# Moving the residual base write of `out` from `deliver` into the expert phase

A Trainium2 kernel in raw Bass, reviewed for correctness before it was run.

## The reference

~~~python
import numpy as np
import jax
import jax.numpy as jnp
def _softmax(x, axis=-1):
    return jax.nn.softmax(x, axis=axis)
def _gelu(x):
    return jax.nn.gelu(x, approximate=True)
def _silu(x):
    return jax.nn.silu(x)
def _sigmoid(x):
    return jax.nn.sigmoid(x)
def _layernorm(x, axis=-1, eps=1e-05):
    m = jnp.mean(x, axis=axis, keepdims=True)
    v = jnp.var(x, axis=axis, keepdims=True)
    return (x - m) / jnp.sqrt(v + eps)
def _scatter_add(tgt, idx, src, axis=0):
    return tgt.at[idx].add(src)
def _segment_sum(src, seg, n):
    return jax.ops.segment_sum(src, seg, n)
kernel_name = 'mk_gps_d1_gnn_r8_5834b6'
def setup_inputs(seed: int=0):
    np.random.seed(seed)
    _w = jnp.asarray
    def _rec_inputs():
        import jax
        import jax.numpy as jnp
        _gk = jax.random.key(seed)
        x = -0.0001074 + 0.9999 * jax.random.normal(jax.random.fold_in(_gk, 1), (6250, 256), jnp.float32)
        _s = jax.random.randint(jax.random.fold_in(_gk, 2), (50000,), 0, 6250, jnp.int32)
        _d = jax.random.randint(jax.random.fold_in(_gk, 3), (50000,), 0, 6250, jnp.int32)
        _loop = jnp.arange(6250, dtype=jnp.int32)
        src = jnp.concatenate([_s, _d, _loop])
        dst = jnp.concatenate([_d, _s, _loop])
        _o = jnp.argsort(dst, stable=True)
        src = src[_o]
        dst = dst[_o]
        return (x, src, dst)
    x, src, dst = _rec_inputs()
    def _L0_gnn_setup():
        import jax, jax.numpy as jnp
        import numpy as np
        N_ENT = 6250
        N_EDGE = 62500
        D = 256
        H1, C1 = (8, 64)
        NEG_SLOPE = 0.2
        LN_EPS = 1e-05
        def _gat_conv(x, edge_index, W, att_src, att_dst, bias, heads, out_ch, concat):
            n = x.shape[0]
            loops = jnp.arange(n)
            src = jnp.concatenate([edge_index[0], loops])
            dst = jnp.concatenate([edge_index[1], loops])
            h = (x @ W).reshape(n, heads, out_ch)
            a_src = jnp.sum(h * att_src[None], axis=-1)
            a_dst = jnp.sum(h * att_dst[None], axis=-1)
            e = jax.nn.leaky_relu(a_src[src] + a_dst[dst], NEG_SLOPE)
            m = jax.lax.stop_gradient(jax.ops.segment_max(e, dst, num_segments=n))
            p = jnp.exp(e - m[dst])
            denom = jax.ops.segment_sum(p, dst, num_segments=n)
            alpha = p / denom[dst]
            out = jax.ops.segment_sum(h[src] * alpha[..., None], dst, num_segments=n)
            out = out.reshape(n, heads * out_ch) if concat else out.mean(axis=1)
            return out + bias
        key = jax.random.key(seed)
        ks = jax.random.split(key, 12)
        s = 0.05
        return {'edge_index': jax.random.randint(ks[0], (2, N_EDGE), 0, N_ENT), 'x': jax.random.normal(ks[1], (N_ENT, D), dtype=jnp.float32), 'ln_w': jnp.ones((D,), jnp.float32), 'ln_b': jnp.zeros((D,), jnp.float32), 'W1': jax.random.normal(ks[2], (D, H1 * C1), dtype=jnp.float32) * s, 'att_src1': jax.random.normal(ks[3], (H1, C1), dtype=jnp.float32) * s, 'att_dst1': jax.random.normal(ks[4], (H1, C1), dtype=jnp.float32) * s, 'b1': jnp.zeros((H1 * C1,), jnp.float32), 'W2': jax.random.normal(ks[5], (H1 * C1, D), dtype=jnp.float32) * s, 'att_src2': jax.random.normal(ks[6], (1, D), dtype=jnp.float32) * s, 'att_dst2': jax.random.normal(ks[7], (1, D), dtype=jnp.float32) * s, 'b2': jnp.zeros((D,), jnp.float32)}
    _L0_gnn_all = _L0_gnn_setup()
    _L0_gnn_in = {k: v for k, v in _L0_gnn_all.items() if k in ('ln_w', 'ln_b', 'W1', 'att_src1', 'att_dst1', 'b1', 'W2', 'att_src2', 'att_dst2', 'b2')}
    del _L0_gnn_all
    def _L0_mix_setup():
        import jax, jax.numpy as jnp
        import numpy as np
        DIM = 256
        HEADS = 4
        DIM_HEAD = 32
        NUM_MEM = 4
        HIDDEN = HEADS * DIM_HEAD
        SCALE = DIM_HEAD ** (-0.5)
        def rmsnorm(x, g):
            n = jnp.linalg.norm(x, axis=-1, keepdims=True)
            return x / jnp.maximum(n, 1e-12) * g * x.shape[-1] ** 0.5
        key = jax.random.key(seed)
        ks = jax.random.split(key, 8)
        B, N = (4, 2048)
        return {'x': jax.random.normal(ks[0], (B, N, DIM), jnp.float32), 't': jax.random.normal(ks[1], (B,), jnp.float32), 'w_qkv': jax.random.normal(ks[2], (DIM, 3 * HIDDEN), jnp.float32) * 0.02, 'mem_kv': jax.random.normal(ks[3], (2, HEADS, DIM_HEAD, NUM_MEM), jnp.float32), 'w_out': jax.random.normal(ks[4], (HIDDEN, DIM), jnp.float32) * 0.02, 'b_out': jnp.zeros((DIM,), jnp.float32), 'g_out': jnp.ones((DIM,), jnp.float32), 'g_pre': jnp.ones((DIM,), jnp.float32)}
    _L0_mix_all = _L0_mix_setup()
    _L0_mix_in = {k: v for k, v in _L0_mix_all.items() if k in ('t', 'w_qkv', 'mem_kv', 'w_out', 'b_out', 'g_out', 'g_pre')}
    del _L0_mix_all
    def _L0_ffn_setup():
        import math
        import jax, jax.numpy as jnp
        import numpy as np
        CAPACITY_FACTOR = 1.25
        key = jax.random.key(seed)
        ks = jax.random.split(key, 5)
        B, L, D, F, E = (8, 1024, 256, 1024, 8)
        h = jax.random.normal(ks[0], (B, L, D), dtype=jnp.float32)
        gate_w = jax.random.normal(ks[1], (D, E), dtype=jnp.float32) * 0.02
        gate_b = jnp.zeros((E,), dtype=jnp.float32)
        w1 = jax.random.normal(ks[2], (E, D, F), dtype=jnp.float32) * (1.0 / math.sqrt(D))
        b1 = jnp.zeros((E, F), dtype=jnp.float32)
        w2 = jax.random.normal(ks[3], (E, F, D), dtype=jnp.float32) * (1.0 / math.sqrt(F))
        b2 = jnp.zeros((E, D), dtype=jnp.float32)
        return {'h': h, 'gate_w': gate_w, 'gate_b': gate_b, 'w1': w1, 'b1': b1, 'w2': w2, 'b2': b2}
    _L0_ffn_all = _L0_ffn_setup()
    _L0_ffn_in = {k: v for k, v in _L0_ffn_all.items() if k in ('gate_w', 'gate_b', 'w1', 'b1', 'w2', 'b2')}
    del _L0_ffn_all
    return {'x': x, 'src': src, 'dst': dst, 'L0_gnn_ln_w': _L0_gnn_in['ln_w'], 'L0_gnn_ln_b': _L0_gnn_in['ln_b'], 'L0_gnn_W1': _L0_gnn_in['W1'], 'L0_gnn_att_src1': _L0_gnn_in['att_src1'], 'L0_gnn_att_dst1': _L0_gnn_in['att_dst1'], 'L0_gnn_b1': _L0_gnn_in['b1'], 'L0_gnn_W2': _L0_gnn_in['W2'], 'L0_gnn_att_src2': _L0_gnn_in['att_src2'], 'L0_gnn_att_dst2': _L0_gnn_in['att_dst2'], 'L0_gnn_b2': _L0_gnn_in['b2'], 'L0_mix_t': _L0_mix_in['t'], 'L0_mix_w_qkv': _L0_mix_in['w_qkv'], 'L0_mix_mem_kv': _L0_mix_in['mem_kv'], 'L0_mix_w_out': _L0_mix_in['w_out'], 'L0_mix_b_out': _L0_mix_in['b_out'], 'L0_mix_g_out': _L0_mix_in['g_out'], 'L0_mix_g_pre': _L0_mix_in['g_pre'], 'L0_ffn_gate_w': _L0_ffn_in['gate_w'], 'L0_ffn_gate_b': _L0_ffn_in['gate_b'], 'L0_ffn_w1': _L0_ffn_in['w1'], 'L0_ffn_b1': _L0_ffn_in['b1'], 'L0_ffn_w2': _L0_ffn_in['w2'], 'L0_ffn_b2': _L0_ffn_in['b2']}
def reference(x, src, dst, L0_gnn_ln_w, L0_gnn_ln_b, L0_gnn_W1, L0_gnn_att_src1, L0_gnn_att_dst1, L0_gnn_b1, L0_gnn_W2, L0_gnn_att_src2, L0_gnn_att_dst2, L0_gnn_b2, L0_mix_t, L0_mix_w_qkv, L0_mix_mem_kv, L0_mix_w_out, L0_mix_b_out, L0_mix_g_out, L0_mix_g_pre, L0_ffn_gate_w, L0_ffn_gate_b, L0_ffn_w1, L0_ffn_b1, L0_ffn_w2, L0_ffn_b2):
    import jax
    import jax.numpy as jnp
    def _L0_gnn_ref(edge_index, x, ln_w, ln_b, W1, att_src1, att_dst1, b1, W2, att_src2, att_dst2, b2):
        import jax, jax.numpy as jnp
        import numpy as np
        N_ENT = 6250
        N_EDGE = 62500
        D = 256
        H1, C1 = (8, 64)
        NEG_SLOPE = 0.2
        LN_EPS = 1e-05
        def _gat_conv(x, edge_index, W, att_src, att_dst, bias, heads, out_ch, concat):
            n = x.shape[0]
            loops = jnp.arange(n)
            src = jnp.concatenate([edge_index[0], loops])
            dst = jnp.concatenate([edge_index[1], loops])
            h = (x @ W).reshape(n, heads, out_ch)
            a_src = jnp.sum(h * att_src[None], axis=-1)
            a_dst = jnp.sum(h * att_dst[None], axis=-1)
            e = jax.nn.leaky_relu(a_src[src] + a_dst[dst], NEG_SLOPE)
            m = jax.lax.stop_gradient(jax.ops.segment_max(e, dst, num_segments=n))
            p = jnp.exp(e - m[dst])
            denom = jax.ops.segment_sum(p, dst, num_segments=n)
            alpha = p / denom[dst]
            out = jax.ops.segment_sum(h[src] * alpha[..., None], dst, num_segments=n)
            out = out.reshape(n, heads * out_ch) if concat else out.mean(axis=1)
            return out + bias
        mu = jnp.mean(x, axis=-1, keepdims=True)
        var = jnp.var(x, axis=-1, keepdims=True)
        h = (x - mu) / jnp.sqrt(var + LN_EPS) * ln_w + ln_b
        h = jax.nn.elu(_gat_conv(h, edge_index, W1, att_src1, att_dst1, b1, H1, C1, True))
        return _gat_conv(h, edge_index, W2, att_src2, att_dst2, b2, 1, D, False)
    def _L0_mix_ref(x, t, w_qkv, mem_kv, w_out, b_out, g_out, g_pre):
        import jax, jax.numpy as jnp
        import numpy as np
        DIM = 256
        HEADS = 4
        DIM_HEAD = 32
        NUM_MEM = 4
        HIDDEN = HEADS * DIM_HEAD
        SCALE = DIM_HEAD ** (-0.5)
        def rmsnorm(x, g):
            n = jnp.linalg.norm(x, axis=-1, keepdims=True)
            return x / jnp.maximum(n, 1e-12) * g * x.shape[-1] ** 0.5
        b, n, c = x.shape
        xn = rmsnorm(x, g_pre)
        qkv = xn @ w_qkv
        q, k, v = jnp.split(qkv, 3, axis=-1)
        def to_heads(z):
            return z.reshape(b, n, HEADS, DIM_HEAD).transpose(0, 2, 3, 1)
        q, k, v = map(to_heads, (q, k, v))
        mk = jnp.broadcast_to(mem_kv[0], (b, HEADS, DIM_HEAD, NUM_MEM))
        mv = jnp.broadcast_to(mem_kv[1], (b, HEADS, DIM_HEAD, NUM_MEM))
        k = jnp.concatenate([mk, k], axis=-1)
        v = jnp.concatenate([mv, v], axis=-1)
        q = jax.nn.softmax(q, axis=-2) * SCALE
        k = jax.nn.softmax(k, axis=-1)
        context = jnp.einsum('bhdn,bhen->bhde', k, v)
        out = jnp.einsum('bhde,bhdn->bhen', context, q)
        out = out.transpose(0, 3, 1, 2).reshape(b, n, HIDDEN)
        out = rmsnorm(out @ w_out + b_out, g_out)
        return out + x
    def _L0_ffn_ref(h, gate_w, gate_b, w1, b1, w2, b2):
        import math
        import jax, jax.numpy as jnp
        import numpy as np
        CAPACITY_FACTOR = 1.25
        B, L, D = h.shape
        E = gate_w.shape[1]
        T = B * L
        C = max(1, math.ceil(CAPACITY_FACTOR * T / E))
        x = h.reshape(T, D)
        logits = x @ gate_w + gate_b
        probs = jax.nn.softmax(logits, axis=-1)
        idx = jnp.argmax(probs, axis=-1)
        prb = jnp.take_along_axis(probs, idx[:, None], axis=1)[:, 0]
        one_hot = jax.nn.one_hot(idx, E, dtype=jnp.float32)
        pos = (jnp.cumsum(one_hot, axis=0) * one_hot).sum(-1).astype(jnp.int32) - 1
        kept = pos < C
        pos_safe = jnp.where(kept, pos, C)
        buf = jnp.zeros((E, C, D), dtype=h.dtype).at[idx, pos_safe].set(x, mode='drop')
        hmid = jax.nn.relu(jnp.einsum('ecd,edf->ecf', buf, w1) + b1[:, None, :])
        ybuf = jnp.einsum('ecf,efd->ecd', hmid, w2) + b2[:, None, :]
        pos_g = jnp.minimum(pos, C - 1)
        y_tok = ybuf[idx, pos_g] * (prb * kept)[:, None]
        y = y_tok.reshape(B, L, D)
        y = jnp.nan_to_num(y, nan=0.0, posinf=10000.0, neginf=-10000.0)
        return y
    edge_index = jnp.stack([src, dst])
    xn = _layernorm(x, axis=-1)
    x = x + _L0_gnn_ref(edge_index, xn, L0_gnn_ln_w, L0_gnn_ln_b, L0_gnn_W1, L0_gnn_att_src1, L0_gnn_att_dst1, L0_gnn_b1, L0_gnn_W2, L0_gnn_att_src2, L0_gnn_att_dst2, L0_gnn_b2) + _L0_mix_ref(xn[None], L0_mix_t, L0_mix_w_qkv, L0_mix_mem_kv, L0_mix_w_out, L0_mix_b_out, L0_mix_g_out, L0_mix_g_pre)[0]
    x = x + _L0_ffn_ref(_layernorm(x, axis=-1)[None], L0_ffn_gate_w, L0_ffn_gate_b, L0_ffn_w1, L0_ffn_b1, L0_ffn_w2, L0_ffn_b2)[0]
    return x
_drawn_inputs = setup_inputs
def setup_inputs(seed=0):
    import zlib
    import numpy as np
    out = dict(_drawn_inputs(seed))
    spreads = {'L0_gnn_ln_w': (1.0, 0.6),
     'L0_gnn_ln_b': (0.0, 0.1),
     'L0_gnn_b1': (0.0, 0.1),
     'L0_gnn_b2': (0.0, 0.1),
     'L0_mix_b_out': (0.0, 0.1),
     'L0_mix_g_out': (1.0, 0.2),
     'L0_mix_g_pre': (1.0, 0.6),
     'L0_ffn_gate_b': (0.0, 0.1),
     'L0_ffn_b1': (0.0, 0.8),
     'L0_ffn_b2': (0.0, 0.8)}
    factors = {'L0_gnn_att_src1': 3.736,
     'L0_gnn_att_dst1': 8.0,
     'L0_gnn_att_src2': 8.0,
     'L0_gnn_att_dst2': 8.0,
     'L0_mix_w_qkv': 8.0,
     'L0_mix_mem_kv': 8.0,
     'L0_mix_w_out': 8.0}
    for name, (base, spread) in spreads.items():
        noise = np.random.default_rng([zlib.crc32(name.encode()), seed]).standard_normal(out[name].shape)
        drawn = base * np.exp(spread * noise) if base else spread * noise
        out[name] = jnp.asarray(drawn.astype(out[name].dtype))
    for name, factor in factors.items():
        out[name] = (out[name] * factor).astype(out[name].dtype)
    return out
~~~

## The kernel before

This version passed the check below.

Parts that the change does not touch are left out, as marked.

~~~python
from contextlib import ExitStack
import math
import concourse.bass as bass
from concourse import mybir
F32 = mybir.dt.float32
I32 = mybir.dt.int32
BF16 = mybir.dt.bfloat16
ALU = mybir.AluOpType
ACT = mybir.ActivationFunctionType
X = mybir.AxisListType.X
RMAX = bass.bass_isa.ReduceOp.max
IndexOn = bass.IndirectOffsetOnAxis
P = 128
N, D = 6250, 256
TILES = -(-N // P)
NP = TILES * P
LAST = N - (TILES - 1) * P
E = 106250
GROUP = 2 * P
GROUPS = -(-E // GROUP)
CROSS = TILES - 1
STEPS = GROUPS + CROSS
SLOTS = 2 * GROUPS + CROSS
KT = 4
PG = GROUPS // KT
PAIRED = GROUPS // 2
# ... lines 27 to 29 left out
HALF = 4 * C1 + 4
ROW1 = 2 * HALF
ROW2 = D + 2
SLOPE = 0.2
EPS = 1e-5
SPREAD = 60.0
BIG = 2.0 ** 100
MH, MD, MEM = 4, 32, 4
QK = MH * MD
KCH = -(-N // 512)
EXPERTS, FF = 8, 1024
CAP = -(-5 * N // (4 * EXPERTS))
CT = -(-CAP // P)
ROWX = 2 * D + 4
AT_W, AT_ID = 2 * D, 2 * D + 1
NOBODY = float(1 << 20)
def tiles(eng, first, last, unroll):
    whole = (last - first) // unroll
    if whole > 1:
        with eng.Fori(0, whole) as i:
            for u in range(unroll):
                yield i * unroll + (first + u), (first + u) % unroll
    else:
        whole = 0
    for s in range(first + whole * unroll, last):
        yield s, s % unroll
def turns(eng, first, last, ring):
    whole = (last - first) // ring
    with eng.Fori(0, whole) as i:
        for u in range(ring):
            yield i * ring + (first + u), (first + u) % ring, i + (first + u) // ring
    for s in range(first + whole * ring, last):
        yield s, s % ring, s // ring
def ring4(eng):
# ... lines 64 to 95 left out
def gps_program(nc, x, src, dst, ln_w, ln_b, W1, att_s1, att_d1, b1, W2, att_s2, att_d2, b2,
# ... lines 97 to 99 left out
    with root:
        def dram(name, shape):
            return nc.dram_tensor(name, shape, F32).ap()
# ... lines 103 to 111 left out
        def allocator(stack):
            def sb(name, shape, dt=F32):
                return stack.enter_context(nc.sbuf_tensor(name, shape, dt))
            def sem(name):
                taken.append(nc.alloc_semaphore(name=name))
                return taken[-1]
            return sb, sem
        sb, sem = allocator(root)
        PS = root.enter_context(nc.psum_tensor("PS", [P, 8, 512], F32))
        ident = sb("ident", [P, P])
# ... lines 122 to 125 left out
        SRC = sb("SRC", [P, SLOTS], I32)
        DST = sb("DST", [P, SLOTS])
        TK = sb("TK", [1, STEPS], I32)
# ... lines 129 to 131 left out
        with ExitStack() as mid:
            sb1, _ = allocator(mid)
            W2A = sb1("W2A", [P, F1 // P, ROW2])
            b1c = sb1("b1c", [P, F1 // P])
            b1m = sb1("b1m", [P, F1 // P])
            AD1 = sb1("AD1", [P, TILES, 16])
            dev.update(W2A=W2A, b1c=b1c, b1m=b1m, AD1=AD1)
            front(nc, allocator, dev)
            ADM = sb1("ADM1", [P, TILES, 2 * H1])
            SELF = sb1("SELF1", [P, TILES, H1])
            ACC = sb1("ACC1", [P, TILES, ROW1])
            walk(nc, allocator, dev, LAYER1, table1, AD1, ADM, SELF, ACC)
            between(nc, allocator, dev, ACC, SELF, AD2)
        recycle()
        weights = sb("weights", [P, 8 * FF + 2 * D + 2 * FF // P])
        carve = carver(weights[:, :])
        w1, w2 = carve("w1", [P, 2, 2, FF]), carve("w2", [P, 2, FF // P, D])
        c2, c1 = carve("c2", [P, 2, D]), carve("c1", [P, 2, FF // P])
        dev.update(c1=c1, c2=c2, w1=w1, w2=w2)
        with ExitStack() as tokens:
            sbt, _ = allocator(tokens)
            XR = sbt("XR", [P, TILES, ROWX])
            with ExitStack() as mid:
                sb2, _ = allocator(mid)
                ADM = sb2("ADM2", [P, TILES, 2])
                SELF = sb2("SELF2", [P, TILES, 1])
                ACC = sb2("ACC2", [P, TILES, D + 1])
                walk2(nc, allocator, dev, table2, AD2, ADM, SELF, ACC, XR, weights[:, :])
                weights_in = [sem(f"weights_in{u}") for u in range(2)]
                deliver(nc, allocator, dev, ACC, SELF, XR, weights_in)
        experts(nc, allocator, dev, weights_in)
        return dev
PIECES = (4, 13, 16, 16)
def front(nc, allocator, dev):
    PS, ident, iota_row, ones, mean, rstd, unit, SRC, DST, TK, AD1 = (dev[k] for k in (
        "PS", "ident", "iota_row", "ones", "mean", "rstd", "unit", "SRC", "DST", "TK", "AD1"))
    W2A, b1c, b1m, table1, x, W1, src, dst = (dev[k] for k in ("W2A", "b1c", "b1m", "table1", "x", "W1", "src", "dst"))
    FROM = [sum(PIECES[:p]) for p in range(len(PIECES) + 1)]
    half = HALF + 8
    whole = TILES - 1
    with ExitStack() as st:
        sb, sem = allocator(st)
        xt = sb("xt", [P, TILES, D])
        Y = sb("Y", [P, 4, D])
        YT = sb("YT", [P, 4, 2, P])
        row = sb("row", [P, 4, ROW1])
        WA = sb("WA", [P, 2, ROW1 + 16])
        BA = sb("BA", [P, ROW1 + 16])
        att = sb("att", [P, 2, F1])
        prod = sb("prod", [P, F1])
        lw, lb = sb("lw", [P, 2]), sb("lb", [P, 2])
        lbw = sb("lbw", [P, 2, P])
        bn = sb("bn", [P, TILES, 6])
        va, ta, nmr = (sb(n, [P, TILES]) for n in ("va", "ta", "nmr"))
        tu, tv = sb("tu", [P, TILES]), sb("tv", [P, TILES])
        att2 = sb("att2", [P, 2, D])
        last_i = sb("last_i", [1, 2 * GROUPS], I32)
        tile_i = sb("tile_i", [1, 2 * GROUPS], I32)
        tile_f = sb("tile_f", [1, 2 * GROUPS])
# ... lines 191 to 195 left out
        SE, DE = sb("SE", [PG, KT, GROUP], I32), sb("DE", [PG, KT, GROUP], I32)
        SF, DF = sb("SF", [PG, KT, GROUP]), sb("DF", [PG, KT, GROUP])
        SEV, DEV = sb("SEV", [CROSS, P], I32), sb("DEV", [CROSS, P], I32)
        SFV, DFV = sb("SFV", [CROSS, P]), sb("DFV", [CROSS, P])
# ... lines 200 to 213 left out
        def _(sp):
            def piece(p):
                a, b = FROM[p], min(FROM[p + 1], whole)
                sp.dma_start(xt[:, a:b, :], x[a * P:b * P, :].rearrange("(t p) n -> p t n", p=P)).then_inc(x_in[p], 16)
            piece(0)
# ... lines 219 to 222 left out
            sp.wait_ge(blanked, 1)
            sp.dma_start(xt[0:LAST, whole, :], x[whole * P:N, :]).then_inc(x_in[-1], 16)
            sp.dma_start(W2A[:, :, 1:1 + D], dev["W2"].rearrange("(k p) n -> p k n", p=P)).then_inc(w2_in, 16)
            for j, v in enumerate(("att_s2", "att_d2")):
# ... lines 227 to 237 left out
        def _(pool):
            pool.memset(xt[:, whole, :], 0.0).then_inc(blanked, 1)
            pool.memset(ident[:, :], 0.0).then_inc(zeroed, 1)
            pool.memset(ones[:, :], 1.0).then_inc(consts, 1)
# ... lines 242 to 512 left out
def walk(nc, allocator, dev, layer, table, AD, ADM, SELF, ACC, arena=None):
    PS, ident, iota_row, ones, SRC, DST, TK = (dev[k] for k in (
        "PS", "ident", "iota_row", "ones", "SRC", "DST", "TK"))
    H, W = layer.heads, layer.wide
    tag = f"w{H}_"
    B = 4
    NB = SLOTS // B
    RING = 6
    assert SLOTS % B == 0
    with ExitStack() as st:
        sb, sem = allocator(st)
        place = sb if arena is None else carver(arena)
        G = place(tag + "G", [P, RING, B, layer.row])
        idx = sb(tag + "idx", [P, RING, B], I32)
        S = place(tag + "S", [P, RING, B, P])
        ident16 = sb(tag + "ident16", [P, P], BF16)
        ST = sb(tag + "ST", [P, 2, B, P], BF16)
        parts = sb(tag + "parts", [P, 3, TILES, 2 * H], BF16)
        rest = sb(tag + "rest", [P, TILES, 2 * H])
        Z = sb(tag + "Z", [P, 2, B, H])
        PW = sb(tag + "PW", [P, RING, B, H])
        SW = None if H > 1 else place(tag + "SW", [P, 2, B, P])
# ... lines 535 to 554 left out
        MX = sb("x" + tag + "MX", [P, TILES, H])
        XZ = sb("x" + tag + "Zb", [P, TILES, H])
# ... lines 557 to 561 left out
        XG = place("x" + tag + "Gx", [P, layer.row])
        xidx = sb("x" + tag + "idx", [P, 1], I32)
        XS = place("x" + tag + "Sx", [P, P])
# ... lines 565 to 571 left out
        HALFWAY = TILES - (28 if H > 1 else 20)
# ... lines 573 to 897 left out
def places(eng, first, last, unroll):
    whole = (last - first) // unroll
    if whole > 1:
        with eng.Fori(0, whole) as i:
            for u in range(unroll):
                yield At(i, unroll, first + u)
        first += whole * unroll
    for n in range(first, last):
        yield At(None, unroll, n)
MIX = {"prepare": (2, 0, 1, 3), "keys": (5, TILES, 1, 5), "context": (59, 2 * (TILES // 4), 1, 5), "fold": (88, 0, 1, 5),
# ... lines 908 to 921 left out
def walk2(nc, allocator, dev, table, AD, ADM, SELF, ACC, XR, rings):
# ... lines 923 to 925 left out
    W = D + 1
    B = 4
    NB = SLOTS // B
    RING = 6
    HOT = 3
    PAIRS = MIX["context"][1] + 1
    assert SLOTS % B == 0
    with ExitStack() as st:
        sb, sem = allocator(st)
        place = carver(rings)
        G = place("w1_G", [P, RING, B, ROW2])
        SW = place("w1_SW", [P, 2, B, P])
        S = place("w1_S", [P, HOT, B, P // 2]).bitcast(BF16)
        idx = sb("w1_idx", [P, RING, B], I32)
        ident16 = sb("w1_ident16", [P, P], BF16)
        ST = sb("w1_ST", [P, 2, B, P], BF16)
        parts = sb("w1_parts", [P, 3, TILES, 2], BF16)
        rest = sb("w1_rest", [P, TILES, 2])
        Z = sb("w1_Z", [P, 2, B, 1])
        PW = sb("w1_PW", [P, RING, B, 1])
        fetched = [sem(f"w1_fetched{r}") for r in range(RING)]
        staged, hot, turned, st_ready, spread, z_ready, weighed, scaled, summed, merged, own, ident_ready, split, parts_ready, released = (
            sem("w1_" + n) for n in ("staged", "hot", "turned", "st_ready", "spread", "z_ready", "weighed", "scaled", "summed", "merged",
                                     "logit_own", "ident16_ready", "split", "parts_ready", "released"))
        early = carver(XR[:, :, :].rearrange("p t n -> p (t n)"))
        ext, exta, extc = sb("xw1_ext", [P, 2]), sb("xw1_exta", [P, 2]), sb("xw1_extc", [2, 1])
        ext_turned, ext_most = sem("xw1_ext_turned"), sem("xw1_ext_most")
        MX, XZ = sb("xw1_MX", [P, TILES, 1]), sb("xw1_Zb", [P, TILES, 1])
# ... lines 954 to 957 left out
        XG = early("xw1_Gx", [P, ROW2])
# ... lines 959 to 962 left out
        HALFWAY = TILES - 20
        blank = early("blank", [P, ROWX])
        XA = early("XA", [P, 6, D])
        YA = early("YA", [P, 2, D])
        YTA = early("YTA", [P, 2, 2, P])
        KE = early("KE", [P, N + MEM])
        V = early("V", [P, TILES, QK])
        KX = early("KX", [P, 2, 2 * P])
        EK = early("EK", [P, 2, 2, P])
        WR = early("WR", [P, 2, 3 * QK])
        WKV = early("WKV", [P, 2, 2 * QK])
        WO = early("WO", [P, D])
# ... lines 975 to 978 left out
        YC = sb("YC", [P, D])
        YT = sb("YTC", [P, 2, P])
        WQ = sb("WQ", [P, 2, QK])
        q = sb("q", [P, 2, QK])
        QT = sb("QT", [P, P])
# ... lines 984 to 1004 left out
        def raw(t):
            return XR[:, bass.ds(t, 1), 0:D].rearrange("p a b -> p (a b)")
        def skip(t):
            return XR[:, bass.ds(t, 1), D:2 * D].rearrange("p a b -> p (a b)")
        @block.sync
        def _(sp):
            with nc.allow_non_contiguous_dma(reason="small vectors"):
# ... lines 1012 to 1014 left out
                for h in range(MH):
                    sp.dma_start(V[LAST:LAST + MEM, TILES - 1, h * MD:(h + 1) * MD],
                                 dev["mem_kv"][1, h].rearrange("d m -> m d")).then_inc(mix_in, 16)
            sp.dma_start(WO[:, :], dev["w_out"]).then_inc(mix_in, 16)
            for tile, v in ((bo, "b_out"), (go, "g_out"), (bb2, "b2")):
                sp.dma_start(tile[:, :], dev[v].partition_broadcast(P)).then_inc(mix_in, 16)
            for t in range(TILES):
                if t >= 6:
                    sp.wait_ge(a_y, t - 5)
                rows = P if t < TILES - 1 else LAST
                sp.dma_start(XA[0:rows, t % 6, :], x[t * P:t * P + rows, :]).then_inc(xa_in[t % 6], 16)
            sp.wait_ge(blank_ready, 2)
# ... lines 1027 to 1031 left out
            for c in range(7):
                a, b = 7 * c, min(7 * c + 7, TILES - 1)
                sp.dma_start(XR[:, a:b, 0:D], x[a * P:b * P, :].rearrange("(t p) n -> p t n", p=P)).then_inc(xc_in[c], 16)
            sp.dma_start(XR[0:LAST, TILES - 1, 0:D], x[(TILES - 1) * P:N, :]).then_inc(xc_in[6], 16)
        @block.gpsimd
        def _(pool):
# ... lines 1038 to 1059 left out
        def _(act):
# ... lines 1061 to 1070 left out
            def keys(a):
# ... lines 1072 to 1086 left out
                def keep(t):
                    if t.among(TILES):
                        rows = LAST if t.fixed and t.base == TILES - 1 else P
                        act.wait_ge(a_kv, t.n + 1)
                        act.activation(KE[:, bass.ds(t.n * P, rows)], PS[:, 3, QK:QK + rows], ACT.Copy)
# ... lines 1092 to 1095 left out
            def context(a):
                def exps(g):
                    if g.among(PAIRS):
                        w = LAST + MEM if g.fixed and g.base == PAIRS - 1 else 2 * P
                        if g.fixed and g.base == 0:
                            act.wait_ge(keys_max, 1)
# ... lines 1102 to 1106 left out
                def copy(g):
                    if g.among(PAIRS):
                        rows, j = (LAST + MEM, 1) if g.fixed and g.base == PAIRS - 1 else (P, 2)
                        act.wait_ge(b_turned, g.n + 1)
                        if not g.fixed or g.base > 1:
# ... lines 1112 to 1201 left out
        def _(pe):
# ... lines 1203 to 1264 left out
            def context(a):
                def turn_k(g):
                    if g.among(PAIRS):
# ... lines 1268 to 1270 left out
                        if g.fixed and g.base == PAIRS - 1:
                            last = pe.transpose(PS[0:LAST + MEM, 1, 0:P], KX[:, g.slot(2), 0:LAST + MEM], ident[:, :])
                        else:
                            for j in range(2):
                                last = pe.transpose(PS[:, 1, j * P:(j + 1) * P], KX[:, g.slot(2), j * P:(j + 1) * P], ident[:, :])
                        last.then_inc(b_turned, 1)
                def product(g):
                    if g.among(PAIRS):
                        pe.wait_ge(b_ek, g.n + 1)
                        if g.fixed and g.base == PAIRS - 1:
                            last = pe.matmul(PS[:, 3, 0:P], EK[0:LAST + MEM, g.slot(2), 0, :], V[0:LAST + MEM, TILES - 1, :], start=False, stop=True)
                        else:
                            for j in range(2):
# ... lines 1284 to 1367 left out
        def _(dve):
# ... lines 1369 to 1413 left out
            def prepare(m):
# ... lines 1415 to 1424 left out
                if m == 2:
                    dve.tensor_scalar(go[:, :], go[:, :], 16.0, None, ALU.mult)
                    dve.tensor_scalar(bo[:, :], bo[:, :], 1.0 / MH, None, ALU.mult)
                    dve.memset(XR[:, TILES - 1, 0:D], 0.0)
                    mix_.link(dve.memset(mask[:, :], 0.0))
                    for h in range(MH):
                        dve.memset(mask[h * MD:(h + 1) * MD, h * MD:(h + 1) * MD], 1.0)
                    mix_.link(dve.tensor_reduce(kmx[:, TILES:TILES + 1], KE[:, N:N + MEM], X, ALU.max))
            def keys(a):
                t = a.back(5)
                if t.among(TILES):
                    rows = LAST if t.fixed and t.base == TILES - 1 else P
                    dve.wait_ge(a_copied, t.n + 1)
                    last = dve.tensor_reduce(column(kmx, t.n), KE[:, bass.ds(t.n * P, rows)], X, ALU.max)
# ... lines 1439 to 1569 left out
def between(nc, allocator, dev, ACC, SELF, AD2):
    PS, ident, table1, table2 = (dev[k] for k in ("PS", "ident", "table1", "table2"))
    W2A, b1c, b1m = (dev[k] for k in ("W2A", "b1c", "b1m"))
    FT = F1 // P
    GR = -(-TILES // 4)
    BANKS = 6
    RING = 16
    with ExitStack() as st:
        sb, sem = allocator(st)
        RD = sb("RD", [P, TILES, H1])
        HR = sb("HR", [P, 4, ROW1])
        HP = sb("HP", [P, RING, F1])
        EX = sb("EX", [P, 4, 4 * P])
        ELT = sb("ELT", [P, 2, FT, 4 * P])
# ... lines 1584 to 1751 left out
PARTS = (13, 18, 12, 6)
def deliver(nc, allocator, dev, ACC, SELF, XR, weights_in):
    PS, ident, ones, iota_row, table2, xbuf, out = (dev[k] for k in ("PS", "ident", "ones", "iota_row", "table2", "xbuf", "out"))
    AT = [sum(PARTS[:g]) for g in range(len(PARTS) + 1)]
    LASTG = len(PARTS) - 1
    NOWHERE = float(1 << 20)
    assert AT[-1] == TILES
    with ExitStack() as st:
        sb, sem = allocator(st)
        HR = sb("HR2", [P, 4, ROW2])
        RD = dev["rstd"]
        bn = dev["DST"][:, 0:6 * TILES].rearrange("p (t a) -> p t a", a=6)
        me, r1, va, ta, nm = (sb(n, [P, TILES]) for n in ("me1", "r1_", "va1", "ta1", "nm1"))
        GW = sb("GW", [P, 2, EXPERTS])
        gb = sb("gb", [P, EXPERTS])
        gs = sb("gs", [P, EXPERTS])
        order = sb("order", [P, EXPERTS])
        XT = sb("XT1", [P, 4, 2, P])
        lmax, first, psum_, place, full = (sb(n, [P, TILES]) for n in ("lmax", "first", "psum_", "place", "full"))
        spare = carver(dev["SRC"][:, :].bitcast(F32))
        EXL, CU = spare("EXL", [P, TILES, EXPERTS]), spare("CU", [P, TILES, EXPERTS])
        LG = dev["DST"][:, 6 * TILES:(6 + EXPERTS) * TILES].rearrange("p (t e) -> p t e", e=EXPERTS)
        OH = sb("OH", [P, TILES, EXPERTS], BF16)
        BASE = sb("BASE", [P, len(PARTS), EXPERTS], BF16)
        MORE = sb("MORE", [P, EXPERTS])
        put = sb("put", [P, TILES], I32)
        tri = sb("tri", [P, P], BF16)
        ones16 = sb("ones16", [P, P], BF16)
        lane = sb("lane", [P, 1])
        mine_in = [sem(f"r_mine_in{u}") for u in range(4)]
        summed, x1_ready, own, record = sem("r_summed"), sem("r_x1_ready"), sem("r_own"), sem("r_record")
        to_root, rooted, to_norm, loaded = sem("g_to_root"), sem("g_rooted"), sem("g_to_norm"), sem("g_loaded")
        xn_ready, turned, copied, lg_done, gate_sum = sem("xn_ready"), sem("g_turned"), sem("g_copied"), sem("lg_done"), sem("g_gate_sum")
        shifted, exped, hot, counted, put_ready, consts = (sem("t_" + n) for n in ("shifted", "exped", "hot", "counted", "put", "consts"))
        placed, written = [sem(f"d_placed{r}") for r in range(4)], sem("d_written")
        block = st.enter_context(nc.Block())
        @block.sync
        def _(sp):
            def fetch(t, u):
                sp.dma_start(HR[:, u, :], table2[bass.ds(t * P, P), :]).then_inc(mine_in[u], 16)
            for t in range(4):
                fetch(t, t)
            sp.dma_start(GW[:, :, :], dev["gate_w"].rearrange("(k p) e -> p k e", p=P)).then_inc(loaded, 16)
            sp.dma_start(gb[:, :], dev["gate_b"].partition_broadcast(P)).then_inc(loaded, 16)
            for t, u in tiles(sp, 4, TILES, 4):
                sp.wait_ge(summed, t - 3)
                fetch(t, u)
            with nc.allow_non_contiguous_dma(reason="a bias per partition"):
                load_weights(sp, dev, 0, 0, weights_in[0])
            sp.wait_ge(written, 16 * (len(PARTS) + 1))
        @block.gpsimd
        def _(pool):
            pool.memset(ones16[:, :], 1.0).then_inc(consts, 1)
            pool.affine_select(out=tri[:, :], in_=ones[:, :], compare_op=ALU.is_gt, fill=0.0,
                               base=0, pattern=[[1, P]], channel_multiplier=-1).then_inc(consts, 1)
            pool.iota(lane[:, :], [[0, 1]], base=0, channel_multiplier=1, allow_small_or_imprecise_dtypes=True).then_inc(consts, 1)
            pool.iota(order[:, :], [[-1, EXPERTS]], base=EXPERTS, channel_multiplier=0, allow_small_or_imprecise_dtypes=True).then_inc(consts, 1)
            pool.iota(XR[:, :, AT_ID], [[P, TILES]], base=0, channel_multiplier=1, allow_small_or_imprecise_dtypes=True).then_inc(record, 1)
            pool.memset(XR[:, :, AT_ID + 1:], 0.0).then_inc(record, 1)
            pool.wait_ge(record, 2)
            for g in range(len(PARTS)):
                pool.wait_ge(xn_ready, AT[g + 1])
                pool.wait_ge(put_ready, g + 1)
                for t in range(AT[g], AT[g + 1]):
                    pool.indirect_dma_start(xbuf, IndexOn(ap=put[:, t:t + 1], axis=0), XR[:, t, :], None,
                                            bounds_check=EXPERTS * CAP - 1, oob_is_err=False).then_inc(placed[t % 4], 16)
            for r in range(4):
                pool.wait_ge(placed[r], 16 * len(range(r, TILES, 4)))
        @block.vector
        def _(dve):
            own_ = Chain(dve, own)
            own_.link(dve.tensor_tensor(RD[:, :], ACC[:, :, D], SELF[:, :, 0], ALU.add))
            own_.link(dve.reciprocal(RD[:, :], RD[:, :]))
            def x1(t):
                return XR[:, t, D:2 * D]
            def total(t):
                dve.wait_ge(mine_in[t % 4], 16 * (t // 4) + 16)
                dve.scalar_tensor_tensor(ACC[:, t, 0:D], HR[:, t % 4, 1:D + 1], SELF[:, t, :], ACC[:, t, 0:D], ALU.mult, ALU.add).then_inc(summed, 1)
# ... lines 1830 to 1845 left out
            def choose(g):
                a, b, w = AT[g], AT[g + 1], PARTS[g]
                s = slice(a, b)
                raw = PS[:, 2 + g % 2, 0:w * EXPERTS].rearrange("p (t e) -> p t e", e=EXPERTS)
# ... lines 1850 to 1873 left out
                dve.wait_ge(hot, g + 1)
                if g < LASTG:
                    own_.link(dve.tensor_reduce(MORE[:, :], OH[:, s, :].rearrange("p t e -> p e t"), X, ALU.add))
                    own_.link(dve.tensor_tensor(BASE[:, g + 1, :], BASE[:, g, :], MORE[:, :], ALU.add))
            def assign(g):
                s, w = slice(AT[g], AT[g + 1]), PARTS[g]
                dve.wait_ge(counted, g + 1)
                own_.link(dve.tensor_tensor(CU[:, s, :], PS[:, 4 + g % 2, 0:w * EXPERTS].rearrange("p (t e) -> p t e", e=EXPERTS), OH[:, s, :], ALU.mult))
                own_.link(dve.tensor_reduce(place[:, s], CU[:, s, :], X, ALU.add))
                own_.link(dve.tensor_scalar(full[:, s], place[:, s], float(CAP), NOWHERE, ALU.is_ge, ALU.mult))
                if g == LASTG:
                    own_.link(dve.tensor_scalar(lane[:, :], lane[:, :], float(LAST), NOWHERE, ALU.is_ge, ALU.mult))
                    own_.link(dve.tensor_tensor(full[:, TILES - 1:TILES], full[:, TILES - 1:TILES], lane[:, :], ALU.add))
                own_.link(dve.scalar_tensor_tensor(place[:, s], first[:, s], -float(CAP), place[:, s], ALU.mult, ALU.add))
                dve.wait_ge(exped, g + 1)
                own_.link(dve.tensor_reduce(psum_[:, s], EXL[:, s, :], X, ALU.add))
                own_.link(dve.reciprocal(XR[:, s, AT_W], psum_[:, s]))
                dve.scalar_tensor_tensor(put[:, s], full[:, s], float(EXPERTS * CAP), place[:, s], ALU.add, ALU.add).then_inc(put_ready, 1)
            own_.link(dve.memset(BASE[:, 0, :], 0.0))
            for g in range(len(PARTS)):
                sums(g)
                if g == 0:
                    dve.wait_ge(consts, 4)
                    dve.wait_ge(loaded, 32)
                    dve.wait_ge(gate_sum, 1)
                    own_.link(dve.tensor_scalar(gs[:, :], PS[:, 6, 0:EXPERTS], 0.5, None, ALU.mult))
                choose(g)
                assign(g)
        @block.scalar
        def _(act):
            def norm(t):
                act.activation(XR[:, t, 0:D], XR[:, t, D:2 * D], ACT.Identity, bias=nm[:, t:t + 1], scale=r1[:, t:t + 1]).then_inc(xn_ready, 1)
            def copy(t):
                act.wait_ge(turned, t + 1)
                if t > 3:
                    act.wait_ge(lg_done, t - 3)
                act.activation(XT[:, t % 4, :, :], PS[:, t % 2, 0:2 * P].rearrange("p (k q) -> p k q", k=2), ACT.Copy).then_inc(copied, 1)
            for g in range(len(PARTS)):
                a, b = AT[g], AT[g + 1]
                s = slice(a, b)
                for t in range(a, b):
                    copy(t)
                act.wait_ge(to_root, g + 1)
                act.activation(ta[:, s], ta[:, s], ACT.Sqrt).then_inc(rooted, 1)
                act.wait_ge(to_norm, g + 1)
                for t in range(a, a + 4):
                    norm(t)
                act.wait_ge(shifted, g + 1)
                act.activation(EXL[:, s, :], EXL[:, s, :], ACT.Exp).then_inc(exped, 1)
                for t in range(a + 4, b):
                    norm(t)
                if g < LASTG:
                    act.dma_start(out[a * P:b * P, :].rearrange("(t p) n -> p t n", p=P), XR[:, s, D:2 * D]).then_inc(written, 16)
                else:
                    act.dma_start(out[a * P:(b - 1) * P, :].rearrange("(t p) n -> p t n", p=P), XR[:, a:b - 1, D:2 * D]).then_inc(written, 16)
                    act.dma_start(out[(b - 1) * P:N, :], XR[0:LAST, b - 1, D:2 * D]).then_inc(written, 16)
        @block.tensor
        def _(pe):
            def turn(t):
                pe.wait_ge(x1_ready, t + 1)
                if t > 1:
                    pe.wait_ge(copied, t - 1)
                for k in range(2):
                    last = pe.transpose(PS[:, t % 2, k * P:(k + 1) * P], XR[:, t, D + k * P:D + (k + 1) * P], ident[:, :])
                last.then_inc(turned, 1)
            def product(t, g):
                at = (t - AT[g]) * EXPERTS
                pe.wait_ge(copied, t + 1)
                for k in range(2):
                    last = pe.matmul(PS[:, 2 + g % 2, at:at + EXPERTS], XT[:, t % 4, k, :], GW[:, k, :], start=k == 0, stop=k == 1)
                last.then_inc(lg_done, 1)
            def count(g):
                a, b, w = AT[g], AT[g + 1], PARTS[g]
                pe.wait_ge(hot, g + 1)
                place_ = PS[:, 4 + g % 2, 0:w * EXPERTS]
                pe.matmul(place_, tri[:, :], OH[:, a:b, :].rearrange("p t e -> p (t e)"), start=True, stop=False)
                pe.matmul(place_.rearrange("p (t e) -> p t e", e=EXPERTS), ones16[:, :], one(BASE[:, g, :], 1, w), start=False, stop=False)
                for i in range(w - 1):
                    later = place_[:, (i + 1) * EXPERTS:].rearrange("p (t e) -> p t e", e=EXPERTS)
                    last = pe.matmul(later, ones16[:, :], one(OH[:, a + i, :], 1, w - 1 - i), start=False, stop=i == w - 2)
                last.then_inc(counted, 1)
            pe.wait_ge(loaded, 32)
            for k in range(2):
                last = pe.matmul(PS[:, 6, 0:EXPERTS], ones[:, :], GW[:, k, :], start=k == 0, stop=k == 1)
            last.then_inc(gate_sum, 1)
            pe.wait_ge(consts, 2)
            for g in range(len(PARTS)):
                a, b = AT[g], AT[g + 1]
                for t in range(a, b):
                    turn(t)
                    if t > a:
                        product(t - 1, g)
                product(b - 1, g)
                count(g)
def experts(nc, allocator, dev, weights_in):
    PS, ident, xbuf, out = (dev[k] for k in ("PS", "ident", "xbuf", "out"))
    w1, w2, c1, c2 = (dev[k] for k in ("w1", "w2", "c1", "c2"))
    KF = FF // P
    CH = [(0, 512), (512, CAP - 512)]
    REST = CAP - (CT - 1) * P
    with ExitStack() as st:
        sb, sem = allocator(st)
        XB = sb("XB", [P, 2, CT, ROWX])
        XT = sb("XT", [P, 2, CT * P])
        HT = sb("HT", [P, KF, CAP])
        who = sb("who", [P, 2, CT], I32)
        Y = sb("Ye", [P, 4, D])
        CL = sb("CL", [P, 2, D])
        YX = sb("YX", [P, 2, D])
        number = sb("numb", [P, 2, D], I32)
        finite = sb("fini", [P, 2, D], I32)
        O = sb("Oe", [P, 4, D])
        rows_in = [sem(f"e_rows_in{u}") for u in range(2)]
        first_in = [sem(f"e_first_in{i}") for i in range(4)]
        scattered = [sem(f"e_scattered{r}") for r in range(4)]
        nobody, passed, released = sem("e_nobody"), sem("e_passed"), sem("e_released")
        turned, copied, up, relu, down, own, o_ready = (sem("e_" + n) for n in ("turned", "copied", "up", "relu", "down", "own", "o_ready"))
        y_ready, who_ready = sem("e_y_ready"), sem("e_who_ready")
        block = st.enter_context(nc.Block())
        PER = 6
        def rows_of(j):
            return P if j < CT - 1 else REST
        def later(e, u):
            return (e - (2 if u == 0 else 1)) * 8 + 16
        @block.sync
        def _(sp):
            def load_rows(e, u):
                sp.dma_start(XB[:, u, :, :], xbuf[bass.ds(e * CAP, CT * P), :].rearrange("(j p) n -> p j n", p=P)).then_inc(rows_in[u], 16)
            for i in range(4):
                sp.dma_start(XB[:, 0, 2 * i:2 * i + 2, :],
                             xbuf[2 * i * P:2 * (i + 1) * P, :].rearrange("(j p) n -> p j n", p=P)).then_inc(first_in[i], 16)
            load_rows(1, 1)
            with nc.allow_non_contiguous_dma(reason="a bias per partition"):
                load_weights(sp, dev, 1, 1, weights_in[1])
            for e, u in tiles(sp, 0, EXPERTS - 2, 2):
                sp.wait_ge(o_ready, CT * e + CT)
                load_rows(e + 2, u)
                with nc.allow_non_contiguous_dma(reason="a bias per partition"):
                    load_weights(sp, dev, e + 2, u, weights_in[u])
        @block.tensor
        def _(pe):
            def turn(e, u):
                if not isinstance(e, int) or e > 0:
                    pe.wait_ge(rows_in[u], later(e, u))
                for i in range(4):
                    n = 4 * e + i
                    if isinstance(e, int) and e == 0:
                        pe.wait_ge(first_in[i], 16)
                    if not isinstance(e, int) or n > 1:
                        pe.wait_ge(copied, n - 1)
# ... lines 2024 to 2028 left out
            def widen(e, u):
                pe.wait_ge(copied, 4 * e + 4)
                pe.wait_ge(weights_in[u], (e - u) * 32 + 64)
                for c, (at, n) in enumerate(CH):
                    for f in range(KF):
                        i = 2 * KF * e + KF * c + f
                        if not isinstance(e, int) or i > 1:
                            pe.wait_ge(relu, i - 1)
                        for k in range(2):
                            last = pe.matmul(PS[:, 2 + f % 2, 0:n], w1[:, u, k, f * P:(f + 1) * P], XT[:, k, at:at + n],
                                             start=k == 0, stop=k == 1)
                        last.then_inc(up, 1)
            def narrow(e, u):
                for j in range(CT):
                    i = CT * e + j
                    pe.wait_ge(relu, 2 * KF * e + (KF if j < 4 else 2 * KF))
                    if not isinstance(e, int) or i > 3:
                        pe.wait_ge(y_ready, i - 3)
                    for f in range(KF):
                        last = pe.matmul(PS[0:rows_of(j), 4 + j % 4, 0:D], HT[:, f, j * P:j * P + rows_of(j)], w2[:, u, f, :],
                                         start=f == 0, stop=f == KF - 1)
                    last.then_inc(down, 1)
            turn(0, 0)
            widen(0, 0)
            turn(1, 1)
            narrow(0, 0)
            for e, u in tiles(pe, 1, EXPERTS - 1, 2):
                widen(e, u)
                turn(e + 1, 1 - u)
                narrow(e, u)
            e = EXPERTS - 1
            widen(e, e % 2)
            narrow(e, e % 2)
        @block.scalar
        def _(act):
            for e, u in tiles(act, 0, EXPERTS, 2):
                act.wait_ge(weights_in[u], (e - u) * 32 + 64)
                for c, (at, n) in enumerate(CH):
                    for f in range(KF):
                        act.wait_ge(up, 2 * KF * e + KF * c + f + 1)
                        act.activation(HT[:, f, at:at + n], PS[:, 2 + f % 2, 0:n], ACT.Relu, bias=c1[:, u, f:f + 1]).then_inc(relu, 1)
        @block.gpsimd
        def _(pool):
            for e, u in tiles(pool, 0, EXPERTS, 2):
                pool.wait_ge(who_ready, 2 * e + 2)
                for j in range(CT):
                    pool.wait_ge(o_ready, CT * e + j + 1)
                    pool.sem_inc(released, 1)
                    pool.indirect_dma_start(out, IndexOn(ap=who[:, u, j:j + 1], axis=0), O[:, j % 4, :], None,
                                            bounds_check=N - 1, oob_is_err=False).then_inc(scattered[j % 4], 16)
            for r in range(4):
                pool.wait_ge(scattered[r], 32 * EXPERTS)
        @block.vector
        def _(dve):
            own_ = Chain(dve, own)
            def copy(e):
                for i in range(4):
                    dve.wait_ge(turned, 4 * e + i + 1)
                    dve.tensor_copy(XT[:, :, 2 * i * P:2 * (i + 1) * P].rearrange("p k (j q) -> p j k q", j=2),
                                    PS[:, i % 2, :].rearrange("p (j k q) -> p j k q", j=2, k=2)).then_inc(copied, 1)
            def evict(e, u, j):
                i = CT * e + j
                n = rows_of(j)
                dve.wait_ge(down, i + 1)
                dve.tensor_tensor(Y[0:n, j % 4, :], PS[0:n, 4 + j % 4, 0:D], c2[0:n, u, :], ALU.add).then_inc(y_ready, 1)
            def finish(e, u):
                if isinstance(e, int) and e == 0:
                    for i in range(4):
                        dve.wait_ge(first_in[i], 16)
                else:
                    dve.wait_ge(rows_in[u], later(e, u))
                if not isinstance(e, int) or e > 1:
# ... lines 2101 to 2136 left out
INS = ["x", "src", "dst", "L0_gnn_ln_w", "L0_gnn_ln_b", "L0_gnn_W1", "L0_gnn_att_src1", "L0_gnn_att_dst1",
# ... lines 2138 to 2150 left out
def kernel(**inputs):
# ... lines 2152 to 2156 left out
    args = [nc.dram_tensor(n, a.shape, mybir.dt.from_np(a.dtype), kind="ExternalInput").ap() for n, a in arrays.items()]
    out = nc.dram_tensor("out", [N, D], F32, kind="ExternalOutput").ap()
# ... lines 2159 to 2162 left out
~~~

## The change

The rows of x1 that give `out` its base value were stored group by group inside `deliver`, whose block could not end until those stores had landed. The change issues them from the scalar queue at the start of `experts`, behind the first expert's row loads, so that they overlap the first expert's matmuls. The GpSimd queue waits for all five stores before its first scatter into `out`, so a scattered row always lands after its base row. `XR` is passed to `experts` as the source.

~~~diff
--- before.py
+++ after.py
@@ -158,9 +158,9 @@
                 ACC = sb2("ACC2", [P, TILES, D + 1])
                 walk2(nc, allocator, dev, table2, AD2, ADM, SELF, ACC, XR, weights[:, :])
                 weights_in = [sem(f"weights_in{u}") for u in range(2)]
                 deliver(nc, allocator, dev, ACC, SELF, XR, weights_in)
-        experts(nc, allocator, dev, weights_in)
+        experts(nc, allocator, dev, weights_in, XR)
         return dev
 PIECES = (4, 13, 16, 16)
 def front(nc, allocator, dev):
     PS, ident, iota_row, ones, mean, rstd, unit, SRC, DST, TK, AD1 = (dev[k] for k in (
@@ -1782,9 +1782,9 @@
         summed, x1_ready, own, record = sem("r_summed"), sem("r_x1_ready"), sem("r_own"), sem("r_record")
         to_root, rooted, to_norm, loaded = sem("g_to_root"), sem("g_rooted"), sem("g_to_norm"), sem("g_loaded")
         xn_ready, turned, copied, lg_done, gate_sum = sem("xn_ready"), sem("g_turned"), sem("g_copied"), sem("lg_done"), sem("g_gate_sum")
         shifted, exped, hot, counted, put_ready, consts = (sem("t_" + n) for n in ("shifted", "exped", "hot", "counted", "put", "consts"))
-        placed, written = [sem(f"d_placed{r}") for r in range(4)], sem("d_written")
+        placed = [sem(f"d_placed{r}") for r in range(4)]
         block = st.enter_context(nc.Block())
         @block.sync
         def _(sp):
             def fetch(t, u):
@@ -1797,9 +1797,8 @@
                 sp.wait_ge(summed, t - 3)
                 fetch(t, u)
             with nc.allow_non_contiguous_dma(reason="a bias per partition"):
                 load_weights(sp, dev, 0, 0, weights_in[0])
-            sp.wait_ge(written, 16 * (len(PARTS) + 1))
         @block.gpsimd
         def _(pool):
             pool.memset(ones16[:, :], 1.0).then_inc(consts, 1)
             pool.affine_select(out=tri[:, :], in_=ones[:, :], compare_op=ALU.is_gt, fill=0.0,
@@ -1921,13 +1920,8 @@
                 act.wait_ge(shifted, g + 1)
                 act.activation(EXL[:, s, :], EXL[:, s, :], ACT.Exp).then_inc(exped, 1)
                 for t in range(a + 4, b):
                     norm(t)
-                if g < LASTG:
-                    act.dma_start(out[a * P:b * P, :].rearrange("(t p) n -> p t n", p=P), XR[:, s, D:2 * D]).then_inc(written, 16)
-                else:
-                    act.dma_start(out[a * P:(b - 1) * P, :].rearrange("(t p) n -> p t n", p=P), XR[:, a:b - 1, D:2 * D]).then_inc(written, 16)
-                    act.dma_start(out[(b - 1) * P:N, :], XR[0:LAST, b - 1, D:2 * D]).then_inc(written, 16)
         @block.tensor
         def _(pe):
             def turn(t):
                 pe.wait_ge(x1_ready, t + 1)
@@ -1964,9 +1958,9 @@
                     if t > a:
                         product(t - 1, g)
                 product(b - 1, g)
                 count(g)
-def experts(nc, allocator, dev, weights_in):
+def experts(nc, allocator, dev, weights_in, XR):
     PS, ident, xbuf, out = (dev[k] for k in ("PS", "ident", "xbuf", "out"))
     w1, w2, c1, c2 = (dev[k] for k in ("w1", "w2", "c1", "c2"))
     KF = FF // P
     CH = [(0, 512), (512, CAP - 512)]
@@ -1985,8 +1979,9 @@
         O = sb("Oe", [P, 4, D])
         rows_in = [sem(f"e_rows_in{u}") for u in range(2)]
         first_in = [sem(f"e_first_in{i}") for i in range(4)]
         scattered = [sem(f"e_scattered{r}") for r in range(4)]
+        written = sem("e_written")
         nobody, passed, released = sem("e_nobody"), sem("e_passed"), sem("e_released")
         turned, copied, up, relu, down, own, o_ready = (sem("e_" + n) for n in ("turned", "copied", "up", "relu", "down", "own", "o_ready"))
         y_ready, who_ready = sem("e_y_ready"), sem("e_who_ready")
         block = st.enter_context(nc.Block())
@@ -2060,16 +2055,22 @@
             widen(e, e % 2)
             narrow(e, e % 2)
         @block.scalar
         def _(act):
+            whole = TILES - 1
+            act.wait_ge(first_in[3], 16)
+            for a in range(0, whole, 12):
+                act.dma_start(out[a * P:(a + 12) * P, :].rearrange("(t p) n -> p t n", p=P), XR[:, a:a + 12, D:2 * D]).then_inc(written, 16)
+            act.dma_start(out[whole * P:N, :], XR[0:LAST, whole, D:2 * D]).then_inc(written, 16)
             for e, u in tiles(act, 0, EXPERTS, 2):
                 act.wait_ge(weights_in[u], (e - u) * 32 + 64)
                 for c, (at, n) in enumerate(CH):
                     for f in range(KF):
                         act.wait_ge(up, 2 * KF * e + KF * c + f + 1)
                         act.activation(HT[:, f, at:at + n], PS[:, 2 + f % 2, 0:n], ACT.Relu, bias=c1[:, u, f:f + 1]).then_inc(relu, 1)
         @block.gpsimd
         def _(pool):
+            pool.wait_ge(written, 16 * 5)
             for e, u in tiles(pool, 0, EXPERTS, 2):
                 pool.wait_ge(who_ready, 2 * e + 2)
                 for j in range(CT):
                     pool.wait_ge(o_ready, CT * e + j + 1)
~~~

## The check

The check is the build for the chip, then a run in the instruction-level simulator with its race detector on. The run must end, and the outputs must be finite and agree with the reference within bounds. The ways it can end:

A. it passes
B. a data race: two accesses to the same memory (SBUF, PSUM or DRAM) that nothing orders, a PSUM bank conflict among them
C. a semaphore race: a wait that different increments can meet, or an increment or clear that is not ordered with a wait and can change what the wait sees
D. deadlock or hang: instructions wait on each other for ever, whether the build finds the cycle, the simulator stops, or the run times out
E. NaN or inf turns up in an output or on the way
F. wrong values: finite, but they differ from the reference by more than the check allows
G. a read of memory that was never written or still holds another tile's data, or an access out of bounds
H. the build refuses the kernel: no space, an operand or instruction that the hardware rules do not allow, or a check of the builder such as low-precision accumulation
I. the chip stops the program with an error

## The review, before the run

**Lifetime of `XR` (least trusted).** `XR = sbt("XR", [P, TILES, ROWX])` is entered on the stack `tokens`. The call `experts(nc, allocator, dev, weights_in, XR)` stands at the indentation of `with ExitStack() as tokens`, so it runs after that stack has closed. The SBUF of `XR` is already free when `experts` allocates `XB`, `XT`, `HT` and the rest. Before the change this was sound, because the last reader of `XR` finished inside `deliver`.

Bytes per partition:
- `XR` is 49 * 516 * 4 = 101136.
- CAP = 977 and CT = 8, so `XB` is 2 * 8 * 516 * 4 = 33024.
- `XT` is 8192 and `HT` is 8 * 977 * 4 = 31264.
- `who`, `Ye`, `CL`, `YX`, `numb`, `fini` and `Oe` add 16448, for a total of 88928.

With stack allocation, `XB` starts where `XR` started. One `XB` row is ROWX floats, exactly one `XR` tile, so `XB` covers tiles 0 to 15. `XT` covers about 16 to 19, `HT` about 20 to 35, and the rest reaches tile 43.

Another placement does not help. `weights` (34880) plus `XR` plus 88928 is 224944 bytes, already above the roughly 208 KiB usable that the Trainium skill's SBUF page gives. Some overlap is forced.

**Who orders the overlapping accesses.** The first new store reads `XR[:, 0:12, D:2*D]`. Its only wait is `act.wait_ge(first_in[3], 16)`.
- The sync queue writes `XB[:, 0, 6:8]` before `first_in[3]`, so tiles 6 and 7 are already replaced when the store starts.
- `first_in[0]` to `first_in[2]` are separate semaphores that the scalar queue never waits on. The skill's DMA page says DMAs on one queue complete in no guaranteed order, so writes to tiles 0 to 5 are unordered with the read.
- `load_rows(1, 1)` writes `XB[:, 1]`, which is tiles 8 to 15, right after the four first loads. Nothing orders it against the stores of tiles 0–11 and 12–23.
- DVE's `copy` writes `XT` over tiles 16 to 19 after waiting only on `turned`.
- The scalar engine's own Relu writes `HT` over tiles 20 to 35 without waiting on `written`. Issuing a DMA is not completing it.

The only wait on `written` is `pool.wait_ge(written, 16 * 5)`, which protects `out` and no SBUF byte. An address-based race detector should report DMA read against DMA write at the first store.

**Would the values show it?** Perhaps not. Each kept token's row of `out` is replaced whole by the scatter, so the base matters only for tokens beyond capacity. Those are counted in token order and come late. A drop in the first 16 tiles needs one expert to take 977 of 2048 tokens. The Relu writes to `HT` come after the stores are queued. The outputs could therefore agree while the race stands.

**Counts.** `range(0, 48, 12)` gives four stores, and the tail store makes five. 5 * 16 = 80 matches the wait. `first_in[3]` receives one increment of 16. Safe.

**Order on `out`.** Every scatter follows the wait for 80, so base before scatter holds. Safe.

**Removed wait in `deliver`.** No DMA there increments `written` any more. The `placed` waits still cover the `xbuf` scatters before the block ends. Safe.

**Deadlock.** The row loads before the loop wait on nothing, the stores wait on one of them, and GpSimd waits on the stores. DVE, PE and ACT can be held back only until the stores land. No cycle.

**Shapes and tail.** `out[whole * P:N]` has 106 rows and `XR[0:LAST, 48, D:2*D]` matches. The four slices cover tiles 0 to 47. Safe.

**PSUM, dtypes, numerics.** No PSUM access changes, and the stores are fp32 to fp32. The bytes now under `XR` were written earlier by `deliver` or by the `XB` loads, so NaN is unlikely.

Chances: A 7%, B 79%, C 1%, D 1%, E 1%, F 6%, G 3%, H 2%, I 0%.

Forecast: B

## The result

The version failed with a data race.

~~~text
RaceCondition: Single-core race (core 0)
READ(XR) without proper synchronization with prior op WRITE(XB) that updates e_rows_in1 to 16, but this READ only waited on e_rows_in1 >= 0. Both are SDMA packets (numbered per (queue, engine) ring, over the whole run, in the order their producers registered them): prior is packets on HWDGE queue of SP (qSPDynamicHW) engines 0,1,2,3,4,5,6,7,8,9,10,11,12,13,14,15 (#245 on engine 0); current is packets on HWDGE queue of Activation (qActDynamicHW) engines 0,1,2,3,4,5,6,7,8,9,10,11,12,13,14,15 (#57 on engine 0): different DMA queues, and nothing but a waited semaphore orders packets across queues. [cut]
Prior Instruction I-33279 :  SP DMACopy out=[dt.float32@XB_set+4128:[[8256, 128], [516, 8], [1, 516]]] in=[dt.float32@xbuf_set+504132:[[516, 128], [66048, 8], [1, 516]]] queue=qSPDynamicHW mode=Copy oob_is_err=True cce_op=AluOpType.bypass single_packet=False ant_dge_precooked=True  update:S[e_rows_in1]+=16
Current Instruction I-34110 : ACT DMACopy wait:S[e_first_in3]>=16 out=[dt.float32@out_set:[[256, 128], [32768, 12], [1, 256]]] in=[dt.float32@XR_set+256:[[25284, 128], [516, 12], [1, 256]]] queue=qActDynamicHW mode=Copy oob_is_err=True cce_op=AluOpType.bypass single_packet=False ant_dge_precooked=True  update:S[e_written]+=16
~~~

## Why

**The fault.** The stores moved to a place where `XR` no longer owns its memory. `XR = sbt("XR", [P, TILES, ROWX])` is allocated on the stack `tokens`. The call `experts(nc, allocator, dev, weights_in, XR)` stands at the indentation of `with ExitStack() as tokens`, so it runs after that stack has closed. The handle stays valid in Python, but the freed bytes are open to the allocations of `experts`, and the message shows that `XB` took some of them.

**Decoding the message.**
- The prior instruction writes `XB_set+4128`. 4128 is 8 * 516, that is `CT * ROWX`, so this is the half `u = 1` of `XB`.
- Its source is `xbuf_set+504132`, and 504132 is 977 * 516, that is `CAP * ROWX`. So it is `load_rows(1, 1)`, which increments `rows_in[1]`.
- The current instruction reads `XR_set+256` over `[516, 12]` and writes `out_set` from offset 0. That is the first new store, `a = 0`, tiles 0 to 11, columns `D:2 * D`.

If `XB` starts where `XR` started, each `XB` row group of 516 floats lies on one `XR` tile. Half `u = 1` then covers tiles 8 to 15, and the store meets it in tiles 8 to 11. The message confirms that the two ranges overlap; it does not print the base addresses.

**Order of events.** The sync queue issues four loads into `XB[:, 0]`, then `load_rows(1, 1)`, with no wait in front of any of them. The scalar queue waits only on `act.wait_ge(first_in[3], 16)` before the first store. The load is on the SP queue and the store on the Activation queue, and the store waited on `e_rows_in1 >= 0`, which means not at all. Nothing orders the two.

**What does not help.** `pool.wait_ge(written, 16 * 5)` orders the stores before the scatters into `out`, and its count is right: four stores and a tail. It protects `out`; the first loads into `XB` do not wait on it. In the earlier version the stores of the same rows were waited on inside `deliver` by `sp.wait_ge(written, 16 * (len(PARTS) + 1))`, before the stack closed.

**Repair.** No repaired version is shown. The smallest one the evidence supports is to undo the move: put the stores and that wait back in `deliver`, and drop the new stores and the wait on `written` from `experts`. The version with that placement passed.

Adding a wait on `rows_in[1]` before the first store (not run) would at most silence this report. It would fix the order as overwrite first, read second, so the store would send `XB` contents to `out`. Keeping `XR` alive during `experts` is not open without shrinking something: `weights`, `XR` and the listed buffers of `experts` come to 224944 bytes per partition. A different route is to have the sync queue wait for all five stores before its first load, with the scalar wait on `first_in[3]` removed so that the two do not block each other (not run). It gives up the intended overlap, and any instruction in the omitted lines of `experts` that writes before the first load lands would need checking too.

**Not settled.** One pair is reported. Later overlaps, such as `XT` and `HT` under the later stores, would follow from the same lifetime error if the buffers lie in allocation order from the start of `XR`, but no run shows them. Whether the final values would have differed is also open, because a scatter rewrites the rows of tokens that were kept.

## On a chip

The race would stand there; wrong values are open: the store can pick up expert rows instead of x1, and rows of `out` that no scatter later rewrites would keep the wrong base; whether these inputs have such rows in the affected tiles is not shown. This rests on the code and on the statement in the Trainium skill's page "DMA: Bandwidth & Descriptors" that only a waited completion semaphore orders one DMA against another.

## The review in hindsight

The forecast was right. The deciding step was noticing that the call "runs after that stack has closed", followed by placing `XB` over tiles 0 to 15. The review named the reported pair: `load_rows(1, 1)` and the first store, "Nothing orders it against the stores of tiles 0–11 and 12–23."

One side claim is weak: that the writes to tiles 0 to 5 "are unordered with the read". Each of the four first loads has 128 as the slowest dimension on both sides, so by the DMA page's rule each runs on all 16 engines of one queue. The same page says an engine's semaphore increment lands only after that engine's earlier writes. By that wording `first_in[3]` at 16 covers the three earlier loads as well, though no run tests it. With `XB` where the review put it, those tiles are then overwritten before the read, in a fixed order, which is a wrong source rather than a race. The page's example of completion that is not FIFO is a later DMA on one engine behind an earlier one on 16; the page's rule for authors is still to wait on each DMA's own completion semaphore.

## What to carry to other kernels

When a DMA is moved to a later phase, check the lifetime of its source as well as the order on its destination: find the stack that owns the buffer and see whether it has closed. A buffer passed on as an argument may already lie under the next phase's allocations, and a wait that protects the destination need not protect the source: see whether the queue that reuses the source bytes is held by it. Where another queue reuses the bytes, the new writer must wait for the old reader's completion; making the reader wait for the writer only fixes the wrong order.
